# A change to a kernel

A Trainium2 kernel in raw Bass. Each change is traced through the code before it is run; then its result is given, and at the end why.

## The inputs

From the reference program:

~~~python
kernel_name = 'mk_adj_ffn_d1_adj_256_29fe9d'
_drawn_inputs = setup_inputs
def setup_inputs(seed: int = 0):
    np.random.seed(seed)
    _w = jnp.asarray
    def _rec_inputs():
        import jax
        import jax.numpy as jnp
        _gk = jax.random.key(seed)
        x = -0.0005207 + 1.001 * jax.random.normal(jax.random.fold_in(_gk, 1), (8192, 256), jnp.float32)
        _a = jax.random.bernoulli(jax.random.fold_in(_gk, 2), 0.000488281, (8192, 8192))
        adj = _a.astype(jnp.int32)
        return x, adj
    x, adj = _rec_inputs()
    def _L0_gnn_setup():
        import jax, jax.numpy as jnp
        import numpy as np
        ALPHA = 0.2
        MASK_VAL = -9000000000000000.0
        key = jax.random.key(seed)
        k1, k2, k3, k4 = jax.random.split(key, 4)
        N, Fin, Fout = (8192, 256, 256)
        h = jax.random.normal(k1, (N, Fin), dtype=jnp.float32)
        adj = jax.random.randint(k2, (N, N), 0, 2, dtype=jnp.int32)
        W = jax.random.normal(k3, (Fin, Fout), dtype=jnp.float32) * 0.06
        a = jax.random.normal(k4, (2 * Fout, 1), dtype=jnp.float32) * 0.06
        return {'h': h, 'adj': adj, 'W': W, 'a': a}
    _L0_gnn_all = _L0_gnn_setup()
    _L0_gnn_in = {k: v for k, v in _L0_gnn_all.items() if k in ('W', 'a', )}
    del _L0_gnn_all
    def _L0_ffn_setup():
        import jax, jax.numpy as jnp
        import numpy as np
        B, K, D = (512, 16, 256)
        E = 32
        H = int(D * 0.25)
        key = jax.random.key(seed)
        ks = jax.random.split(key, 7)
        d_rs = D ** (-0.5)
        h_rs = H ** (-0.5)
        x = jax.random.normal(ks[0], (B, K, D), dtype=jnp.float32)
        router_w = jax.random.uniform(ks[1], (E, D), jnp.float32, -d_rs, d_rs)
        router_b = jax.random.uniform(ks[2], (E,), jnp.float32, -d_rs, d_rs)
        W1 = jax.random.uniform(ks[3], (E, D, H), jnp.float32, -h_rs, h_rs)
        b1 = jax.random.uniform(ks[4], (E, H), jnp.float32, -h_rs, h_rs)
        W2 = jax.random.uniform(ks[5], (E, H, D), jnp.float32, -d_rs, d_rs)
        b2 = jax.random.uniform(ks[6], (E, D), jnp.float32, -d_rs, d_rs)
        return {'x': x, 'router_w': router_w, 'router_b': router_b, 'W1': W1, 'b1': b1, 'W2': W2, 'b2': b2}
    _L0_ffn_all = _L0_ffn_setup()
    _L0_ffn_in = {k: v for k, v in _L0_ffn_all.items() if k in ('router_w', 'router_b', 'W1', 'b1', 'W2', 'b2', )}
    del _L0_ffn_all
    return {
        "x": x,
        "adj": adj,
        "L0_gnn_W": _L0_gnn_in["W"],
        "L0_gnn_a": _L0_gnn_in["a"],
        "L0_ffn_router_w": _L0_ffn_in["router_w"],
        "L0_ffn_router_b": _L0_ffn_in["router_b"],
        "L0_ffn_W1": _L0_ffn_in["W1"],
        "L0_ffn_b1": _L0_ffn_in["b1"],
        "L0_ffn_W2": _L0_ffn_in["W2"],
        "L0_ffn_b2": _L0_ffn_in["b2"],
    }
def setup_inputs(seed=0):
    import zlib
    import numpy as np
    out = dict(_drawn_inputs(seed))
    spreads = {}
    factors = {'L0_ffn_b1': 6.415}
    for name, (base, spread) in spreads.items():
        noise = np.random.default_rng([zlib.crc32(name.encode()), seed]).standard_normal(out[name].shape)
        drawn = base * np.exp(spread * noise) if base else spread * noise
        out[name] = jnp.asarray(drawn.astype(out[name].dtype))
    for name, factor in factors.items():
        out[name] = (out[name] * factor).astype(out[name].dtype)
    return out
~~~

## The kernel

This version passes the check below. Parts that the changes do not touch are left out, as marked.

~~~python
import concourse.bass as bass
from concourse import mybir
from collections import namedtuple
from contextlib import ExitStack
P = 128
D = 256
DH = D // P
E = 32
H = 64
ROW = 260
Q = 4
TOP = 8
K = 16
KD = 5
KT = K - KD
GATHERS = KD + 1
RING = 12
STORES = 3
TAIL = 3
THIRDS = 3
# ... lines 21 to 23 left out
GROUP = 8
# ... lines 25 to 29 left out
Does = namedtuple("Does", "ahead search decode attend fetch prepare post place")
def gat_moe(nc, x, adj, gW, ga, rw, rb, W1, b1, W2, b2, out, table, region):
    f32, i32, u32 = mybir.dt.float32, mybir.dt.int32, mybir.dt.uint32
    bf16, f8 = mybir.dt.bfloat16, mybir.dt.float8e4
    ALU, ACT, AX = mybir.AluOpType, mybir.ActivationFunctionType, mybir.AxisListType
    N = x.shape[0]
    NS = N // P
    NG = NS // GROUP
    LAG = NG // 2
    C = N // Q
    WORDS = C // FOLD
# ... lines 41 to 43 left out
    DIGITS = (BASE ** PAIRS - 1) // (BASE - 1)
    NONE_WORD = 0.9375 - 2 * DIGITS
# ... lines 46 to 52 stand in the diff
            return ctx.enter_context(nc.sbuf_tensor(name, shape, dt))
        def ps(name, shape, dt=f32):
            return ctx.enter_context(nc.psum_tensor(name, shape, dt))
        def sem(name):
            return ctx.enter_context(nc.semaphore(name))
# ... lines 58 to 60 left out
        before = sb("before", [P, P], bf16)
# ... lines 62 to 77 left out
        minus_half = sb("minus_half", [P, GROUP])
# ... lines 79 to 97 left out
        diag = sb("diag", [P, 8, P])
# ... lines 99 to 101 left out
        s1 = sb("s1", [P, NS])
        s2 = sb("s2", [P, NS])
        raw_all = sb("raw_all", [P, THIRDS * 2 * C], i32)
# ... lines 105 to 122 left out
        slot_col = [sb(f"slot_col{i}", [P, KT]) for i in range(2)]
        slot_key = sb("slot_key", [P, 1])
        slot_pick = sb("slot_pick", [P, KT])
        slot_s = sb("slot_s", [P, KT])
        slot_p = sb("slot_p", [P, 1])
        begun = sb("begun", [P, P])
        to_slot = [sb(f"to_slot{i}", [P, P]) for i in range(2)]
        to_row = [sb(f"to_row{i}", [P, P]) for i in range(2)]
# ... lines 131 to 138 stand in the diff
        mx = sb("mx", [P, 1])
        nmx = sb("nmx", [P, 1])
# ... lines 141 to 143 left out
        table_rows_sb = [G_all[:, i * GROUP:(i + 1) * GROUP, :] for i in range(2)]
        hh = sb("hh", [P, D])
        um = sb("um", [P, D])
        ex = sb("ex", [P, D])
# ... lines 148 to 154 stand in the diff
        lmax = sb("lmax", [P, TOP])
        lidx = sb("lidx", [P, TOP], u32)
        ef = sb("ef", [P, 1])
        oh = sb("oh", [P, E], bf16)
        count = sb("count", [P, E])
# ... lines 160 to 166 stand in the diff
        le = sb("le", [P, E])
        le2 = sb("le2", [P, E])
# ... lines 169 to 173 left out
        scores = raw_all[:, 0:N].bitcast(f32)
# ... lines 175 to 180 left out
        free = raw_all[:, N:N + 2 * C].bitcast(f32)
        xb = [free[:, i * ROW:(i + 1) * ROW] for i in range(RING)]
# ... lines 183 to 191 left out
        psO = [ps(f"psO{i}", [P, 512]) for i in range(2)]
# ... lines 193 to 218 left out
        raw_in = [sem(f"raw_in{b}") for b in range(THIRDS)]
# ... lines 220 to 230 left out
        v_slot = sem("v_slot")
        v_slot_s = sem("v_slot_s")
# ... lines 233 to 239 stand in the diff
        v_diag = sem("v_diag")
        pe_o = sem("pe_o")
        a_h = sem("a_h")
        v_post = sem("v_post")
        v_place = sem("v_place")
        a_ex = sem("a_ex")
        pl_rs2 = sem("pl_rs2")
        pe_t2 = sem("pe_t2")
        a_x2 = sem("a_x2")
# ... lines 249 to 255 stand in the diff
        d_wh = sem("d_wh")
        d_v = sem("d_v")
# ... lines 258 to 262 left out
        xb_in = [sem(f"xb_in{i}") for i in range(RING)]
# ... lines 264 to 271 left out
        y_out = [sem(f"y_out{i}") for i in range(STORES)]
# ... lines 273 to 277 left out
        def groups(eng, step):
            for g in range(NG):
                step(g, g % 2, g // 2, g > 0, g + 1 < NG)
# ... lines 281 to 298 stand in the diff
                for u in range(u0, u1):
                    step(u, u % 2, does(u), divmod(u + first, THIRDS))
            def loop(u0, u1):
                assert u0 % 2 == 0 and (u1 - u0) % 6 == 0
                with eng.Fori(0, (u1 - u0) // 6) as i:
                    for c in range(6):
                        turn, rest = divmod(u0 + first + c, THIRDS)
                        step(i * 6 + (u0 + c), c % 2, does(u0), (i * 2 + turn, rest))
            peeled(0, 4)
            loop(4, NS - LAG - 2)
            peeled(NS - LAG - 2, NS + 2)
        def half_place(strip, h):
            turn, rest = strip
            n = 2 * rest + h
            return n % THIRDS, turn * 2 + n // THIRDS
# ... lines 314 to 322 left out
        def blocks_loop(eng, stages):
            def step(i, r, turn):
                for stage, lag in stages:
                    if not isinstance(i, int) or 0 <= i - lag < BLOCKS:
                        stage(i - lag, (r - lag) % RING, turn if lag <= r else turn - 1)
            eng.wait_ge(v_plan, PLAN_STEPS)
# ... lines 329 to 336 left out
            with eng.If(steps > TURNS * RING):
                for i in range(TURNS * RING, BLOCKS + TAIL):
                    step(i, i % RING, i // RING)
# ... lines 340 to 342 left out
        def _(sp):
            sp.dma_start(w_raw[:, :, :], gW.rearrange("(h p) n -> p h n", p=P)).then_inc(w_in, 16)
            def load_group(g, par, i):
# ... lines 346 to 348 left out
                sp.dma_start(x_sb[:, bass.ds(g * GROUP, GROUP), :],
                             x[bass.ds(g * GROUP * P, GROUP * P), :].rearrange("(r p) d -> p r d", p=P)
                             ).then_inc(xg_in[par], 16)
            def load_half(t, strip, h):
                b, count = half_place(strip, h)
                if not isinstance(t, int) or t or h:
                    sp.wait_ge(a_sg, t * Q + 2 * h)
                    sp.nop(nofuse=True)
                sp.dma_start(raw_all[:, b * 2 * C:(b + 1) * 2 * C], adj[bass.ds(t * P, P), h * 2 * C:(h + 1) * 2 * C]).then_inc(raw_in[b], 16)
            def load_strip(t, strip):
                for h in range(2):
                    load_half(t, strip, h)
            def group(g, par, i, behind, ahead):
                load_group(g, par, i)
                load_half(i, divmod(i, THIRDS), par)
            groups(sp, group)
            load_strip(LAG, divmod(LAG, THIRDS))
            def load_weights(part):
# ... lines 367 to 372 left out
                quarter = E // LAG
# ... lines 374 to 378 left out
            def load_pads(part):
                for e in range(part * E // LAG, (part + 1) * E // LAG):
                    at = e // 2 * SPAN + e % 2 * (SPAN - P)
                    sp.dma_start(region[at:at + P, :], pad_row[:, :]).then_inc(pad_out, 16)
            def step(u, par, do, strip):
                if do.ahead:
                    load_strip(u + LAG + 1, strip)
                if isinstance(u, int) and NS - LAG <= u < NS:
                    load_weights(u - NS + LAG)
                    load_pads(u - NS + LAG)
# ... lines 389 to 392 left out
            with sp.If(flag > 0):
                def dense(t, par):
                    with sp.Fori(0, NS) as b:
                        sp.wait_ge(d_v, t * DV_STRIP + b * DV_A + 1)
                        sp.nop(nofuse=True)
                        sp.dma_start(adj_block[:, :], adj[bass.ds(t * P, P), bass.ds(b * P, P)]).then_inc(d_in, 16)
                        sp.wait_ge(d_in, (t * NS + b) * 16 + 16)
                        sp.nop(nofuse=True)
                    with sp.Fori(0, NS) as b:
                        sp.wait_ge(d_v, t * DV_STRIP + NS * DV_A + 2 + b * 2 + 1)
                        sp.nop(nofuse=True)
                        sp.dma_start(G[0][:, 0, :], table[bass.ds(b * P, P), :]).then_inc(d_wh, 16)
# ... lines 405 to 407 left out
                    sp.nop(nofuse=True)
# ... lines 409 to 428 stand in the diff
                sp.nop(nofuse=True)
                sp.dma_start(xb[r][:, :], region[bass.ds(row, P), :]).then_inc(xb_in[r], 16)
            blocks_loop(sp, [(load_block, 0)])
        @block.gpsimd
        def _(pool):
# ... lines 434 to 436 left out
            pool.memset(minus_half[:, :], -0.5).then_inc(consts, 1)
# ... lines 438 to 467 left out
            def inverse_stds(g):
                pool.wait_ge(v_var, g + 1)
                pool.nop(nofuse=True)
                pool.tensor_tensor(rs[g % 2][:, :], ve[:, :], minus_half[:, :], ALU.pow).then_inc(pl_rs, 1)
# ... lines 472 to 474 left out
            pool.dma_start(region[NULL_ROW:NULL_ROW + P, :], pad_row[:, :]).then_inc(null_out, 16)
            last_row = pool.to_reg(N - 1)
            mean_row = pool.to_reg(N)
            last_region_row = pool.to_reg(NULL_ROW - 1)
# ... lines 479 to 501 left out
            pool.dma_start(table[N:N + 1, :], mean_sb[:, :]).then_inc(mean_out, 16)
# ... lines 503 to 506 left out
            pool.wait_ge(tab_out[1], 16 * GROUP // CHUNK * NG // 2)
# ... lines 508 to 551 stand in the diff
            flag = pool.value_load(flag_i[0:1, 0:1], min_val=0, max_val=4 * P)
            with pool.If(flag > 0):
                def dense(t, par):
                    inverse_std(t + NS, par)
                    scatter(t + NS, par)
                dense_strips(pool, dense)
                pool.wait_ge(v_plan, 2 * PLAN_STEPS)
            def store_block(b, r, turn):
                pool.wait_ge(v_y, b + 1 + RING)
                pool.nop(nofuse=True)
                pool.indirect_dma_start(
                    out=out[:, :], out_offset=bass.IndirectOffsetOnAxis(ap=tok[r % STORES][:, 0:1], axis=0),
                    in_=yb[r % STORES][:, :], in_offset=None, bounds_check=last_row, oob_is_err=False
                ).then_inc(y_out[r % STORES], 16)
            steps = blocks_loop(pool, [(store_block, TAIL)])
            with pool.If(steps > TURNS * RING):
                for k in range(STORES):
                    pool.wait_ge(y_out[k], 16 * ((BLOCKS + STORES - 1 - k) // STORES))
                    pool.nop(nofuse=True)
            with pool.If(steps < TURNS * RING + 1):
                rows_out = pool.value_load(steps_i[0:1, 1:2], min_val=16, max_val=16 * BLOCKS)
                for k in range(STORES):
# ... lines 574 to 576 left out
        def _(act):
# ... lines 578 to 594 left out
            def signs(t, par, q, strip, bytes=range(2)):
                b, count = half_place(strip, q // 2)
                act.wait_ge(raw_in[b], count * 16 + 16)
# ... lines 598 to 611 left out
            def attention_sum(w, par):
                act.wait_ge(pe_o, w + 3)
                act.wait_ge(v_post, w * VP + VP + 2)
                act.activation(hh[:, :], psO[par][:, 0:D], ACT.Copy, scale=rden[par][:, 0:1]).then_inc(a_h, 1)
# ... lines 616 to 625 left out
            def count_tail(u, par):
                act.wait_ge(pe_slot, u + 1)
                act.wait_ge(v_dec, u * VD + VD)
                with nc.allow_low_precision(reason="counts of at most 11 are exact"):
                    act.activation(tail_sign[par][:, :], keys[:, bass.ds(u, 1), KD:K].rearrange("p o k -> p (o k)"), ACT.Sign,
                                   accum_out=tails[:, bass.ds(u, 1)]).then_inc(a_tail, 1)
# ... lines 632 to 637 left out
            def step(u, par, do, strip):
                if do.post:
                    attention_sum(u - 1, 1 - par)
                if do.prepare:
                    count_tail(u + 2, par)
                if do.ahead:
                    signs(u + LAG + 1, 1 - par, 0, strip)
                if do.place:
                    transposes2(u - 2)
                if do.ahead:
                    signs(u + LAG + 1, 1 - par, 1, strip)
                if do.attend:
                    softmax_exp(u)
                if do.post:
                    elu_exp(u - 1)
                if do.ahead:
                    signs(u + LAG + 1, 1 - par, 2, strip)
                    signs(u + LAG + 1, 1 - par, 3, strip)
# ... lines 656 to 658 left out
            with act.If(flag > 0):
                def dense(t, par):
                    with act.Fori(0, NS) as b:
                        act.wait_ge(d_v, t * DV_STRIP + NS * DV_A + 2 + b * 2 + 1)
                        act.activation(diag[:, 1, :], scores[:, bass.ds(b * P, P)], ACT.Exp, bias=nmx[:, 0:1],
                                       accum_out=dsum[:, bass.ds(b, 1)]).then_inc(d_a, 1)
# ... lines 665 to 686 left out
            act.wait_ge(ffn_in, 16 * (2 + 3 * LAG))
# ... lines 688 to 690 left out
        def _(v):
# ... lines 692 to 695 left out
            v.sem_inc(v_y, RING)
# ... lines 697 to 702 left out
            for q in range(Q):
                v.memset(word_no[P // 2:P, q, :], q * C / 2 / UNIT)
            v.memset(most_words[:, :], NONE_WORD).then_inc(v_const, 1)
            v.memset(pad_row[:, 0:D + 2], 0.0)
# ... lines 707 to 718 stand in the diff
                v.wait_ge(pe_w, h + 1)
                v.tensor_copy(w_t[:, h, :], psT[:, 0:D]).then_inc(v_w, 1)
            for h in range(DH):
                v.tensor_copy(w_aug[:, h, 0:D], w_raw[:, h, :]).then_inc(v_w, 1)
            def search(t, q):
                v.wait_ge(pe_fold, t * 2 + q // 2 + 5)
                if q == 0 and (not isinstance(t, int) or t):
# ... lines 726 to 741 left out
            def decode_words(t):
                at = t * VD
                v.wait_ge(v_dec, at + 3)
                v.tensor_scalar(word_i[:, :], word16[:, :], float(4 * DIGITS), float(UNIT), ALU.add, ALU.mult).then_inc(v_dec, 1)
# ... lines 746 to 751 left out
            def decode_columns(t):
                at = t * VD
                v.wait_ge(v_dec, at + 6)
                v.scalar_tensor_tensor(out=code[:, :].rearrange("p (n r) -> p n r", r=FOLD),
                                       in0=bits[:, :, FOLD:FOLD + 1].to_broadcast([P, K, FOLD]), scalar=-2.0,
                                       in1=code_base[:, :, :], op0=ALU.mult, op1=ALU.add).then_inc(v_dec, 1)
            def decode_keys(t):
                at = t * VD
                v.wait_ge(v_dec, at + 7)
                v.scalar_tensor_tensor(out=key[:, :].rearrange("p (n r) -> p n r", r=FOLD), in0=bits[:, :, 0:FOLD], scalar=0.0,
                                       in1=code[:, :].rearrange("p (n r) -> p n r", r=FOLD),
                                       op0=ALU.is_gt, op1=ALU.mult).then_inc(v_dec, 1)
# ... lines 764 to 778 left out
            def decode_keep(t):
                at = t * VD
                v.wait_ge(v_dec, at + 11)
                v.tensor_copy(keys[:, bass.ds(t, 1), :], key16[:, :].unsqueeze(1)).then_inc(v_dec, 1)
            def x_rows(s):
                return x_sb[:, bass.ds(s, 1), :].rearrange("p o d -> p (o d)")
            def group_stats(g, par, i, r):
# ... lines 786 to 788 left out
                v.bn_stats(st[:, r, :], x_rows(g * GROUP + r)).then_inc(v_st, 1)
# ... lines 790 to 796 left out
            def table_rows(g, par, i, r):
# ... lines 798 to 804 left out
                v.tensor_scalar(table_rows_sb[par][:, r, 0:D + 2], psW[r % 2][:, 0:D + 2], rs[par][:, r:r + 1], None,
                                ALU.mult).then_inc(v_wh, 1)
                if r == GROUP - 1:
                    v.wait_ge(v_wh, g * GROUP + GROUP + 2)
                    v.tensor_copy(s2[:, bass.ds(g * GROUP, GROUP)], table_rows_sb[par][:, :, D])
                    v.tensor_copy(s1[:, bass.ds(g * GROUP, GROUP)], table_rows_sb[par][:, :, D + 1]).then_inc(v_s, 1)
            def prepare(g, par, i, behind, ahead):
# ... lines 812 to 847 left out
            for h in range(DH):
                v.wait_ge(pe_w, DH + 2)
                v.scalar_tensor_tensor(out=w_aug[:, h, :], in0=psW[1][:, 0:D + 2], scalar=-1.0 / D, in1=w_aug[:, h, :],
                                       op0=ALU.mult, op1=ALU.add).then_inc(v_w, 1)
# ... lines 852 to 854 left out
            for k in range(2):
                v.tensor_scalar(word_no[0:P // 2, :, k * half:(k + 1) * half],
                                slot_no[0:P // 2, 0:half].unsqueeze(1).to_broadcast([P // 2, Q, half]),
                                float(k * half), 1.0 / UNIT, ALU.add, ALU.mult).then_inc(v_fold_w, 1)
# ... lines 859 to 865 left out
            v.tensor_scalar(mean_sb[:, 0:D + 1], psL[0:1, 0:D + 1], 1.0 / N, None, ALU.mult).then_inc(v_wh, 1)
            v.wait_ge(rb_in, 16)
            v.wait_ge(v_s, NG)
            def indices(u, par):
                v.wait_ge(v_dec, u * VD + VD)
                v.tensor_scalar(idx[par][:, 0:KD], keys[:, bass.ds(u, 1), 0:KD].rearrange("p o k -> p (o k)"), -1.0, float(N),
                                ALU.mult, ALU.add).then_inc(v_idx, 1)
            def slots_of_rows(u, par):
# ... lines 874 to 878 left out
                if not isinstance(u, int) or u >= 2:
                    v.wait_ge(pe_slot_p, u - 1)
                v.scalar_tensor_tensor(out=to_slot[par][:, :], in0=slot_no[:, :], scalar=tail_row[par][:, KT + 1:KT + 2],
                                       in1=begun[:, :], op0=ALU.is_lt, op1=ALU.mult).then_inc(v_to_slot, 1)
            def rows_of_slots(u, par):
# ... lines 884 to 887 left out
                v.scalar_tensor_tensor(out=slot_col[par][:, :], in0=tail_no[:, :], scalar=slot_row[par][:, KT:KT + 1],
# ... lines 889 to 892 left out
                v.tensor_tensor_reduce(out=slot_pick[:, :], in0=slot_row[par][:, 0:KT], in1=slot_col[par][:, :], scale=1.0,
# ... lines 894 to 910 stand in the diff
                                       op0=ALU.add, op1=ALU.add).then_inc(v_sm, 1)
                v.wait_ge(v_sm, at + 3)
                v.scalar_tensor_tensor(out=ee[:, :], in0=sc[:, :], scalar=ALPHA, in1=sc[:, :],
                                       op0=ALU.mult, op1=ALU.max).then_inc(v_sm, 1)
                v.wait_ge(v_sm, at + 4)
                v.tensor_reduce(nmx[:, :], ee[:, :], AX.X, ALU.max, negate=True).then_inc(v_sm, 1)
            def row_weights(u, par):
                v.wait_ge(a_p, u + 1)
                v.reciprocal(rden[par][:, :], den[:, :])
                v.wait_ge(pe_o, u + 2)
                v.nop(nofuse=True)
                v.tensor_tensor(diag[:, 0:KD, :], ident[:, :].unsqueeze(1).to_broadcast([P, KD, P]),
                                pr[:, 0:KD].unsqueeze(2).to_broadcast([P, KD, P]), ALU.mult).then_inc(v_diag, 1)
            def slot_weights(u, par):
                v.wait_ge(pe_slot_p, u + 1)
                v.tensor_tensor_reduce(out=slot_pick[:, :], in0=psW[1][:, 0:KT], in1=slot_col[par][:, :], scale=1.0,
                                       scalar=0.0, op0=ALU.mult, op1=ALU.add, accum_out=slot_p[:, :]).then_inc(v_diag, 1)
                v.wait_ge(v_diag, 3 * u + 2)
                v.tensor_scalar(diag[:, KD, :], to_row[par][:, :], slot_p[:, 0:1], None, ALU.mult).then_inc(v_diag, 1)
# ... lines 930 to 936 left out
            def post_x1(w, par, rows, stored=None):
                v.wait_ge(v_post, w * VP + 2 * VP + 2)
                if stored is not None:
                    v.wait_ge(sc_out[par], stored)
                v.tensor_tensor(x1[par][:, 0:D], el[:, :], rows, ALU.add).then_inc(v_post, 1)
            def post_stats(w, par):
                v.wait_ge(v_post, w * VP + 2 * VP + 3)
                v.bn_stats(st2[:, :], x1[par][:, 0:D]).then_inc(v_post, 1)
            def post_mean(w, par):
                v.wait_ge(v_post, w * VP + 2 * VP + 4)
                v.nop(nofuse=True)
                v.bn_aggr(x1[par][:, D:D + 2], st2[:, :]).then_inc(v_post, 1)
            def post_variance(w, par, strip):
                v.wait_ge(v_post, w * VP + 2 * VP + 5)
                v.tensor_scalar(ve2[:, :], x1[par][:, D + 1:D + 2], EPS, None, ALU.add).then_inc(v_post, 1)
                v.tensor_copy(x1[par][:, D + 2:D + 3], token_no[:, bass.ds(strip, 1)]).then_inc(v_post, 1)
            def post_norm(w, par):
                v.wait_ge(pl_rs2, w + 1)
                v.tensor_scalar(xn2[:, :], x1[par][:, 0:D], x1[par][:, D:D + 1], x1[par][:, D + 1:D + 2],
                                ALU.subtract, ALU.mult).then_inc(v_post, 1)
# ... lines 957 to 970 left out
            def place_one_hot(w):
                v.wait_ge(v_place, w * VE + VE + 4)
                v.scalar_tensor_tensor(out=oh[:, :], in0=expert_no[:, :], scalar=ef[:, 0:1], in1=direction[:, :],
                                       op0=ALU.is_equal, op1=ALU.mult).then_inc(v_place, 1)
# ... lines 975 to 978 left out
            def place_pick(w):
# ... lines 980 to 991 stand in the diff
                post_min(w)
                post_elu(w)
                v.wait_ge(xr_in[par], loaded)
                post_x1(w, par, xr[par], stored)
                post_stats(w, par)
                post_mean(w, par)
                post_variance(w, par, strip)
                post_norm(w, par)
                place_logits(w)
                place_best(w)
                place_argmax(w)
                place_expert(w)
                place_one_hot(w)
                place_ranks(w)
                place_pick(w)
                place_position(w, par)
# ... lines 1008 to 1018 left out
                                       op0=ALU.is_gt, op1=ALU.add).then_inc(v_flag, 1)
            def half_up(u, par):
# ... lines 1021 to 1033 stand in the diff
                    search(t - 1, 3)
                    merge_first(t - 1)
# ... lines 1036 to 1042 stand in the diff
                if do.post:
                    post_min(w)
# ... lines 1045 to 1047 left out
                if do.attend:
                    row_weights(u, par)
                if do.post:
                    post_elu(w)
# ... lines 1052 to 1072 stand in the diff
                    decode_keep(t - 1)
                if do.prepare:
                    slots_of_rows(u + 2, par)
                if do.place:
                    place_logits(y)
                    place_best(y)
                    place_argmax(y)
# ... lines 1080 to 1090 stand in the diff
                    flag_sum()
            rounds(v, step)
# ... lines 1093 to 1098 left out
            def make_plan(done):
# ... lines 1100 to 1103 left out
                v.wait_ge(v_plan, planned(v.tensor_tensor(tokens[:, :], tokens[:, :], direction[:, :], ALU.mult)))
# ... lines 1105 to 1119 left out
                v.wait_ge(v_plan, planned(v.tensor_scalar(plan[:, 2:3], plan[:, 1:2], part_no[:, 0:1], -float(P), ALU.subtract, ALU.mult)))
# ... lines 1121 to 1127 left out
                v.wait_ge(v_plan, planned(v.tensor_scalar(plan[:, 5:6], plan[:, 0:1], float(E), float(NULL_ROW), ALU.is_ge, ALU.mult)))
                v.wait_ge(v_plan, planned(v.tensor_tensor(plan[:, 2:3], plan[:, 2:3], plan[:, 3:4], ALU.mult)))
# ... lines 1130 to 1132 left out
                v.wait_ge(v_plan, planned(v.tensor_scalar(steps_f[:, 0:1], sums[src][0:1, E - 1:E], float(TAIL), None, ALU.add)))
                v.wait_ge(v_plan, planned(v.tensor_scalar(turn_of[:, :], expert_no[0:1, :], float(RING), steps_f[:, 0:1],
# ... lines 1135 to 1137 left out
                v.wait_ge(v_plan, planned(v.tensor_scalar(steps_i[:, 1:2], steps_f[:, 1:2], 16.0 * RING / STORES,
                                                          -16.0 * TAIL / STORES, ALU.mult, ALU.add)))
                v.wait_ge(pe_plan, done + 1)
# ... lines 1141 to 1146 left out
            with v.If(flag > 0):
# ... lines 1148 to 1150 left out
                def dense(t, par):
                    A = t * DV_STRIP + 1
                    with v.Fori(0, NS) as b:
                        at = A + b * DV_A
                        v.tensor_scalar(diag[:, 0, :], ident[:, :], s2[:, bass.ds(b, 1)], None, ALU.mult).then_inc(d_v, 1)
                        v.wait_ge(d_in, (t * NS + b) * 16 + 16)
                        v.tensor_scalar(diag[:, 2, :], adj_block[:, :], 0.0, None, ALU.is_gt).then_inc(d_v, 1)
                        v.wait_ge(d_v, at + 2)
                        v.wait_ge(d_pe, t * 3 * NS + b + 1)
                        v.tensor_scalar(diag[:, 3, :], psC[:, 0:P], s1[:, bass.ds(t, 1)], None, ALU.add).then_inc(d_v, 1)
                        v.tensor_scalar(diag[:, 4, :], diag[:, 2, :], -1.0, -MASK_VAL, ALU.add, ALU.mult).then_inc(d_v, 1)
                        v.wait_ge(d_v, at + 4)
                        v.scalar_tensor_tensor(out=diag[:, 5, :], in0=diag[:, 3, :], scalar=ALPHA, in1=diag[:, 3, :],
                                               op0=ALU.mult, op1=ALU.max).then_inc(d_v, 1)
                        v.wait_ge(d_v, at + 5)
                        v.tensor_tensor(diag[:, 6, :], diag[:, 5, :], diag[:, 2, :], ALU.mult).then_inc(d_v, 1)
                        v.wait_ge(d_v, at + 6)
                        v.tensor_tensor(scores[:, bass.ds(b * P, P)], diag[:, 6, :], diag[:, 4, :], ALU.add).then_inc(d_v, 1)
# ... lines 1169 to 1172 left out
                    v.tensor_scalar(nmx[:, :], mx[:, :], -1.0, None, ALU.mult)
                    v.memset(dacc[:, :], 0.0).then_inc(d_v, 1)
                    with v.Fori(0, NS) as b:
                        v.wait_ge(d_pe, t * 3 * NS + NS + b * 2 + 1)
                        v.tensor_copy(diag[:, 7, :], psT[:, 0:P]).then_inc(d_v, 1)
                        v.wait_ge(d_pe, t * 3 * NS + NS + b * 2 + 2)
                        v.tensor_tensor(dacc[:, :], dacc[:, :], psO[0][:, 0:D], ALU.add).then_inc(d_v, 1)
                    v.wait_ge(d_v, at + 2 + 2 * NS)
# ... lines 1181 to 1187 stand in the diff
                v.wait_ge(xb_in[r], turn * 16 + 16)
                if not isinstance(b, int) or b >= 2:
                    v.wait_ge(pe_xb, b - 1)
                v.tensor_scalar(xnb[r % 2][:, :], xb[r][:, 0:D], xb[r][:, D:D + 1], xb[r][:, D + 1:D + 2],
                                ALU.subtract, ALU.mult).then_inc(v_xb, 1)
            def block_rows(b, r, turn):
                v.wait_ge(pe_y, b + 1)
                if not isinstance(b, int) or b >= STORES:
                    v.wait_ge(y_out[r % STORES], turn * (16 * RING // STORES) + r // STORES * 16)
                v.tensor_copy(tok[r % STORES][:, :], xb[r][:, D + 2:D + 3])
                v.scalar_tensor_tensor(out=yb[r % STORES][:, :], in0=psO[r % 2][:, 0:D], scalar=0.0, in1=xb[r][:, 0:D],
# ... lines 1199 to 1201 left out
        def _(pe):
            pe.sem_inc(pe_xT, 2)
            pe.sem_inc(pe_wh, 2)
            pe.sem_inc(pe_o, 2)
# ... lines 1206 to 1289 left out
            def tail_ends(u):
# ... lines 1291 to 1294 left out
                pe.matmul(psW[0][:, D:D + 1], before[:, :], tails[:, bass.ds(u, 1)], start=True, stop=True)
                pe.matmul(psW[0][:, D + 1:D + 2], upto[:, :], tails[:, bass.ds(u, 1)], start=True, stop=True).then_inc(pe_ends, 1)
# ... lines 1297 to 1302 left out
            def tail_scores(u, par):
                pe.wait_ge(v_slot_s, u + 1)
                if not isinstance(u, int) or u:
                    pe.wait_ge(v_diag, u * 3 - 1)
                pe.nop(nofuse=True)
                pe.matmul(psW[1][:, 0:KT], to_row[par][:, :], slot_s[:, :], start=True, stop=True).then_inc(pe_row_s, 1)
            def tail_weights(u, par):
# ... lines 1310 to 1323 stand in the diff
                pe.nop(nofuse=True)
                for h in range(DH):
# ... lines 1326 to 1345 left out
                pe.matmul(psW[0][0:1, P:P + NS], ones_b[:, 0:1], tails[:, :], start=True, stop=True).then_inc(pe_flag, 1)
# ... lines 1347 to 1353 stand in the diff
                    tail_ends(u + 2)
                if do.search:
                    fold(u + LAG, par, 0)
                if do.ahead:
                    keep_busy(u, par, 2)
                if do.attend:
                    tail_weights(u, par)
# ... lines 1361 to 1367 stand in the diff
                    fold(u + LAG, par, 1)
                if do.prepare:
                    tail_slots(u + 2, par)
                if do.place:
                    ranks(u - 2)
                if do.post:
                    post_transposes(u - 1)
                if do.ahead:
                    keep_busy(u + 1, 1 - par, 9)
                if isinstance(u, int) and u == NS:
                    flag_counts()
            rounds(pe, step)
            def plan_rows(done):
                pe.wait_ge(v_plan, done * PLAN_STEPS + PLAN_ROWS)
# ... lines 1382 to 1388 left out
            with pe.If(flag > 0):
                def dense(t, par):
                    with pe.Fori(0, NS) as b:
                        pe.wait_ge(d_v, t * DV_STRIP + 1 + b * DV_A + 1)
                        pe.matmul(psC[:, 0:P], ones_f[:, :], diag[:, 0, :], start=True, stop=True).then_inc(d_pe, 1)
                    with pe.Fori(0, NS) as b:
                        pe.wait_ge(d_a, t * NS + b + 1)
                        pe.transpose(psT[:, 0:P], diag[:, 1, :], ident[:, :]).then_inc(d_pe, 1)
                        pe.wait_ge(d_v, t * DV_STRIP + 1 + NS * DV_A + 2 + 2 * b + 1)
                        pe.wait_ge(d_wh, (t * NS + b) * 16 + 16)
                        pe.matmul(psO[0][:, 0:D], diag[:, 7, :], G[0][:, 0, 0:D], start=True, stop=True).then_inc(d_pe, 1)
# ... lines 1400 to 1416 left out
            def block_output(b, r, turn):
                e = pe.value_load(plan_i[0:1, bass.ds(b + P, 1)], min_val=0, max_val=E - 1)
                pe.wait_ge(a_hT, b + 1)
                pe.wait_ge(v_y, b + RING - 1)
# ... lines 1421 to 1423 left out
            pe.wait_ge(ffn_in, 16 * (2 + 3 * LAG))
# ... lines 1425 to 1427 left out
def kernel(**inputs):
# ... lines 1429 to 1437 left out
    N = arrays["in_x"].shape[0]
# ... lines 1439 to 1443 left out
~~~

## The check

Each version is built for the chip and then run in the instruction-level simulator with its race detector on. The run must end, and the outputs must be finite and agree with the reference within bounds. A version can fail by a data race, a semaphore race, a deadlock, NaN or inf, wrong values, a read of memory that it has not written, or a refusal by the build. The simulator fills memory that was never written with NaN and refuses most reads of bytes that still belong to an earlier tile.

## Change 1, to the kernel above

~~~diff
--- before.py
+++ after.py
@@ -46,7 +46,7 @@
     SPAN = N + 2 * P
     BLOCKS = NS + E - 1
     NULL_ROW = E // 2 * SPAN
-    assert RING % STORES == 0 and RING % 2 == 0 and TAIL % STORES == 0 and 2 * GROUP >= GROUP + GATHERS and BLOCKS // RING <= E and LAG % 2 == 0 and NS % (2 * GROUP) == 0 and NS >= LAG + 4 and 3 * RING <= BLOCKS <= P
+    assert RING % STORES == 0 and RING % 2 == 0 and TAIL % STORES == 0 and THIRDS * GATHERS >= 2 * GROUP and BLOCKS // RING <= E and LAG % 2 == 0 and NS % (2 * GROUP) == 0 and NS >= LAG + 4 and 3 * RING <= BLOCKS <= P
     ctx = ExitStack()
     with ctx:
         def sb(name, shape, dt=f32):
@@ -131,8 +131,8 @@
         most_tail = sb("most_tail", [1, 1])
         most_words = sb("most_words", [P, Q])
         idx = [sb(f"idx{i}", [P, GATHERS], u32) for i in range(2)]
-        G_all = sb("G_all", [P, 2 * GROUP, ROW])
-        G = [G_all[:, i * GROUP:i * GROUP + GATHERS, :] for i in range(2)]
+        G_all = sb("G_all", [P, THIRDS * GATHERS, ROW])
+        G = [G_all[:, i * GATHERS:(i + 1) * GATHERS, :] for i in range(THIRDS)]
         sc = sb("sc", [P, K])
         pen = sb("pen", [P, K])
         ee = sb("ee", [P, K])
@@ -148,7 +148,7 @@
         el = sb("el", [P, D])
         st2 = sb("st2", [P, 6])
         ve2 = sb("ve2", [P, 1])
-        x1 = [sb(f"x1{i}", [P, ROW]) for i in range(2)]
+        x1 = [sb(f"x1{i}", [P, ROW]) for i in range(THIRDS)]
         xn2 = sb("xn2", [P, D])
         xT2 = sb("xT2", [P, DH, P])
         lg = sb("lg", [P, E])
@@ -160,7 +160,7 @@
         c2 = sb("c2", [P, E])
         c3 = sb("c3", [P, E])
         posf = sb("posf", [P, 1])
-        posu = [sb(f"posu{i}", [P, 1], u32) for i in range(2)]
+        posu = [sb(f"posu{i}", [P, 1], u32) for i in range(THIRDS)]
         nbi = sb("nbi", [P, E], i32)
         nbj = sb("nbj", [P, E], i32)
         cum = [sb(f"cum{i}", [P, E // 2 + E]) for i in range(3)]
@@ -233,7 +233,7 @@
         v_tail_idx = sem("v_tail_idx")
         pe_row_s = sem("pe_row_s")
         pe_slot_p = sem("pe_slot_p")
-        gat = [sem(f"gat{i}") for i in range(2)]
+        gat = [sem(f"gat{i}") for i in range(THIRDS)]
         null_out = sem("null_out")
         v_sm = sem("v_sm")
         a_p = sem("a_p")
@@ -249,7 +249,7 @@
         pe_lg = sem("pe_lg")
         pe_cum = sem("pe_cum")
         xr_in = [sem(f"xr_in{i}") for i in range(2)]
-        sc_out = [sem(f"sc_out{i}") for i in range(2)]
+        sc_out = [sem(f"sc_out{i}") for i in range(THIRDS)]
         v_flag = sem("v_flag")
         pe_flag = sem("pe_flag")
         d_in = sem("d_in")
@@ -281,18 +281,24 @@
         def does(u):
             return Does(ahead=u + LAG + 1 < NS, search=u + LAG < NS, decode=u + LAG - 1 < NS, attend=u < NS, fetch=u + 1 < NS, prepare=u + 2 < NS,
                         post=1 <= u < NS + 1, place=2 <= u < NS + 2)
+        def third(slot, d):
+            turn, rest = slot
+            return turn + (rest + d) // THIRDS, (rest + d) % THIRDS
+        def strips_of_third(k):
+            return (NS + THIRDS - 1 - k) // THIRDS
         def rounds(eng, step):
             def peeled(u0, u1):
                 for u in range(u0, u1):
-                    step(u, u % 2, does(u))
+                    step(u, u % 2, divmod(u, THIRDS), does(u))
             def loop(u0, u1):
-                if u1 > u0:
-                    with eng.Fori(u0 // 2, u1 // 2) as i:
-                        for par in range(2):
-                            step(i * 2 + par, par, does(u0))
+                assert u0 % 2 == 0 and (u1 - u0) % 6 == 0
+                with eng.Fori(0, (u1 - u0) // 6) as i:
+                    for c in range(6):
+                        turn, rest = divmod(u0 + c, THIRDS)
+                        step(i * 6 + (u0 + c), c % 2, (i * 2 + turn, rest), does(u0))
             peeled(0, 4)
             loop(4, NS - LAG - 2)
-            peeled(max(4, NS - LAG - 2), NS + 2)
+            peeled(NS - LAG - 2, NS + 2)
         def rounds_of_six(eng, step):
             first = LAG + 1
             def peeled(u0, u1):
@@ -409,20 +415,18 @@
                     sp.dma_start(xr[par], x[bass.ds(t * P, P), :]).then_inc(xr_in[par], 16)
                 dense_strips(sp, dense)
                 sp.wait_ge(v_plan, 2 * PLAN_STEPS)
-                sp.wait_ge(sc_out[0], 16 * NS)
-                sp.nop(nofuse=True)
-                sp.wait_ge(sc_out[1], 16 * NS)
-                sp.nop(nofuse=True)
+                for par in range(2):
+                    sp.wait_ge(sc_out[par], 16 * strips_of_third(par) + 8 * NS)
+                    sp.nop(nofuse=True)
             sp.wait_ge(v_plan, PLAN_STEPS)
             sp.nop(nofuse=True)
             sp.wait_ge(pad_out, 16 * E)
             sp.nop(nofuse=True)
             sp.wait_ge(null_out, 16)
             sp.nop(nofuse=True)
-            sp.wait_ge(sc_out[0], 8 * NS)
-            sp.nop(nofuse=True)
-            sp.wait_ge(sc_out[1], 8 * NS)
-            sp.nop(nofuse=True)
+            for k in range(THIRDS):
+                sp.wait_ge(sc_out[k], 16 * strips_of_third(k))
+                sp.nop(nofuse=True)
             def load_block(b, r, turn):
                 row = sp.value_load(plan_i[0:1, bass.ds(b, 1)], min_val=0, max_val=NULL_ROW)
                 sp.wait_ge(v_y, b + 1)
@@ -508,44 +512,46 @@
             pool.nop(nofuse=True)
             pool.wait_ge(mean_out, 16)
             pool.nop(nofuse=True)
-            def gather(par, k0, k1, done):
+            def gather(buf, par, k0, k1):
                 for k in range(k0, k1):
                     pool.indirect_dma_start(
-                        out=G[par][:, k, :], out_offset=None, in_=table[:, :],
+                        out=G[buf][:, k, :], out_offset=None, in_=table[:, :],
                         in_offset=bass.IndirectOffsetOnAxis(ap=idx[par][:, k:k + 1], axis=0),
-                        bounds_check=mean_row if k == 0 else last_row, oob_is_err=False).then_inc(done[par], 16)
-            def gather_waits(u, par):
+                        bounds_check=mean_row if k == 0 else last_row, oob_is_err=False).then_inc(gat[buf], 16)
+            def gather_edges(u, par, buf):
                 pool.wait_ge(v_idx, u + 1)
                 pool.nop(nofuse=True)
-                pool.wait_ge(pe_o, u + 1)
+                if not isinstance(u, int) or u >= THIRDS:
+                    pool.wait_ge(pe_o, u)
+                    pool.nop(nofuse=True)
+                gather(buf, par, 0, KD)
+            def gather_tail(u, par, buf):
+                pool.wait_ge(v_tail_idx, u + 1)
                 pool.nop(nofuse=True)
-            def inverse_std(w, par):
+                gather(buf, par, KD, GATHERS)
+            def inverse_std(w, buf):
                 pool.wait_ge(v_post, w * VP + 2 * VP + 6)
                 pool.nop(nofuse=True)
-                pool.tensor_tensor(x1[par][:, D + 1:D + 2], ve2[:, :], minus_half[:, 0:1], ALU.pow).then_inc(pl_rs2, 1)
-            def scatter(w, par):
+                pool.tensor_tensor(x1[buf][:, D + 1:D + 2], ve2[:, :], minus_half[:, 0:1], ALU.pow).then_inc(pl_rs2, 1)
+            def scatter(w, buf):
                 pool.wait_ge(v_place, w * VE + VE + VE)
                 pool.nop(nofuse=True)
                 pool.indirect_dma_start(
-                    out=region[:, :], out_offset=bass.IndirectOffsetOnAxis(ap=posu[par][:, 0:1], axis=0),
-                    in_=x1[par][:, :], in_offset=None, bounds_check=last_region_row, oob_is_err=False
-                ).then_inc(sc_out[par], 16)
-            def gather_tail(u, par):
-                pool.wait_ge(v_tail_idx, u + 1)
-                pool.nop(nofuse=True)
-                gather(par, KD, GATHERS, gat)
-            gather_waits(0, 0)
-            gather(0, 0, KD, gat)
-            gather_tail(0, 0)
-            def step(u, par, do):
+                    out=region[:, :], out_offset=bass.IndirectOffsetOnAxis(ap=posu[buf][:, 0:1], axis=0),
+                    in_=x1[buf][:, :], in_offset=None, bounds_check=last_region_row, oob_is_err=False
+                ).then_inc(sc_out[buf], 16)
+            gather_edges(0, 0, 0)
+            gather_tail(0, 0, 0)
+            gather_edges(1, 1, 1)
+            def step(u, par, slot, do):
                 if do.fetch:
-                    gather_waits(u + 1, 1 - par)
-                    gather(1 - par, 0, KD, gat)
-                    gather_tail(u + 1, 1 - par)
+                    gather_tail(u + 1, 1 - par, third(slot, 1)[1])
+                if do.prepare:
+                    gather_edges(u + 2, par, third(slot, 2)[1])
                 if do.post:
-                    inverse_std(u - 1, 1 - par)
+                    inverse_std(u - 1, third(slot, -1)[1])
                 if do.place:
-                    scatter(u - 2, par)
+                    scatter(u - 2, third(slot, -2)[1])
             rounds(pool, step)
             pool.wait_ge(v_flag, 6)
             pool.nop(nofuse=True)
@@ -707,12 +713,14 @@
             v.memset(pad_row[:, D + 2:ROW], NO_TOKEN)
             v.memset(pen[:, :], 0.0)
             v.memset(row_total[:, :], 0.0)
-            v.memset(G_all[:, :, D + 2:ROW], 0.0)
+            v.memset(G_all[:, 0:2 * GROUP, D + 2:ROW], 0.0)
+            v.memset(G_all[:, 2 * GROUP:THIRDS * GATHERS, :], 0.0)
             for i in range(3):
                 v.memset(cum[i][:, :], 0.0)
             v.memset(mean_sb[:, :], 0.0)
+            for k in range(THIRDS):
+                v.memset(x1[k][:, :], 0.0)
             for par in range(2):
-                v.memset(x1[par][:, :], 0.0)
                 v.memset(w1_b[par][:, :], 0.0)
             v.memset(slot_s[:, :], 0.0).then_inc(v_const, 1)
             for h in range(DH):
@@ -894,17 +902,18 @@
                                        scalar=0.0, op0=ALU.mult, op1=ALU.add, accum_out=slot_key[:, :]).then_inc(v_slot, 1)
                 v.wait_ge(v_slot, at + 4)
                 v.tensor_scalar(idx[par][:, KD:KD + 1], slot_key[:, :], -1.0, float(N), ALU.mult, ALU.add).then_inc(v_tail_idx, 1)
-            def slot_scores(u, par, i16):
-                v.wait_ge(gat[par], i16)
+            def slot_scores(u, par, slot):
+                turn, buf = slot
+                v.wait_ge(gat[buf], turn * (16 * GATHERS) + 16 * GATHERS)
                 v.wait_ge(pe_row_s, u)
-                v.tensor_scalar(slot_s[:, :], slot_col[par][:, :], G[par][:, KD, D:D + 1], None, ALU.mult).then_inc(v_slot_s, 1)
+                v.tensor_scalar(slot_s[:, :], slot_col[par][:, :], G[buf][:, KD, D:D + 1], None, ALU.mult).then_inc(v_slot_s, 1)
             def penalties(u):
                 v.tensor_scalar(pen[:, 1:K], keys[:, bass.ds(u, 1), 1:K].rearrange("p o k -> p (o k)"), 0.0,
                                 MASK_VAL / ALPHA, ALU.is_equal, ALU.mult).then_inc(v_sm, 1)
-            def softmax(u, par):
+            def softmax(u, buf):
                 at = u * VS
                 v.wait_ge(v_sm, at + 1)
-                v.scalar_tensor_tensor(out=sc[:, 0:KD], in0=G[par][:, 0:KD, D], scalar=s1[:, bass.ds(u, 1)], in1=pen[:, 0:KD],
+                v.scalar_tensor_tensor(out=sc[:, 0:KD], in0=G[buf][:, 0:KD, D], scalar=s1[:, bass.ds(u, 1)], in1=pen[:, 0:KD],
                                        op0=ALU.add, op1=ALU.add).then_inc(v_sm, 1)
                 v.wait_ge(pe_row_s, u + 1)
                 v.scalar_tensor_tensor(out=sc[:, KD:K], in0=psW[1][:, 0:KT], scalar=s1[:, bass.ds(u, 1)], in1=pen[:, KD:K],
@@ -980,12 +989,13 @@
                 v.wait_ge(v_place, w * VE + VE + 7)
                 v.tensor_tensor_reduce(out=c3[:, :], in0=c2[:, :], in1=oh[:, :], scale=1.0, scalar=0.0,
                                        op0=ALU.mult, op1=ALU.add, accum_out=posf[:, :]).then_inc(v_place, 1)
-            def place_position(w, par):
+            def place_position(w, buf):
                 v.wait_ge(v_place, w * VE + VE + 8)
-                v.scalar_tensor_tensor(out=posu[par][:, :], in0=posf[:, :], scalar=-1.0, in1=posf[:, :],
+                v.scalar_tensor_tensor(out=posu[buf][:, :], in0=posf[:, :], scalar=-1.0, in1=posf[:, :],
                                        op0=ALU.mult, op1=ALU.max).then_inc(v_place, 1)
             slots_of_rows(0, 0)
             indices(0, 0)
+            indices(1, 1)
             rows_of_slots(0, 0)
             slots_of_rows(1, 1)
             def post_all(w, par, loaded, stored, strip):
@@ -1021,13 +1031,16 @@
                 return (u - par) * 8 + 16
             def half_done(w, par):
                 return (w - par) * 8
-            def step(u, par, do):
+            def step(u, par, slot, do):
                 t, w, y = u + LAG, u - 1, u - 2
+                reused, buf = third(slot, -1)
                 if do.fetch:
-                    indices(u + 1, 1 - par)
                     rows_of_slots(u + 1, 1 - par)
                 if do.attend:
-                    slot_scores(u, par, half_up(u, par) * GATHERS)
+                    slot_scores(u, par, slot)
+                if do.prepare:
+                    indices(u + 2, par)
+                if do.attend:
                     penalties(u)
                 if do.decode:
                     search(t - 1, 2)
@@ -1036,7 +1049,7 @@
                     merge_rest(t - 1)
                     merge_second(t - 1)
                 if do.attend:
-                    softmax(u, par)
+                    softmax(u, slot[1])
                 if do.decode:
                     decode_words(t - 1)
                     decode_bits(t - 1)
@@ -1052,21 +1065,21 @@
                 if do.decode:
                     decode_first(t - 1)
                 if do.post:
-                    post_x1(w, 1 - par, x_rows(w), None if isinstance(w, int) and w < 2 else half_done(w, 1 - par))
+                    post_x1(w, buf, x_rows(w), None if isinstance(w, int) and w < THIRDS else reused * 16)
                 if do.attend:
                     slot_weights(u, par)
                 if do.decode:
                     decode_rest(t - 1)
                 if do.post:
-                    post_stats(w, 1 - par)
+                    post_stats(w, buf)
                 if do.decode:
                     decode_second(t - 1)
                 if do.post:
-                    post_mean(w, 1 - par)
+                    post_mean(w, buf)
                 if do.search:
                     search(t, 0)
                 if do.post:
-                    post_variance(w, 1 - par, w)
+                    post_variance(w, buf, w)
                 if do.search:
                     search(t, 1)
                 if do.decode:
@@ -1080,11 +1093,11 @@
                     place_expert(y)
                     place_one_hot(y)
                 if do.post:
-                    post_norm(w, 1 - par)
+                    post_norm(w, buf)
                 if do.place:
                     place_ranks(y)
                     place_pick(y)
-                    place_position(y, par)
+                    place_position(y, third(slot, -2)[1])
                 if isinstance(u, int) and u == NS - 1:
                     flag_parts()
                 if isinstance(u, int) and u == NS:
@@ -1181,7 +1194,7 @@
                     v.tensor_reduce(den[:, :], dsum[:, :], AX.X, ALU.add)
                     v.drain()
                     v.reciprocal(rden[0][:, :], den[:, :]).then_inc(d_v, 1)
-                    post_all(t + NS, par, half_up(t, par), half_done(t, par) + 8 * NS, t)
+                    post_all(t + NS, par, half_up(t, par), half_done(t, par) + 16 * strips_of_third(par), t)
                 dense_strips(v, dense)
                 make_plan(1)
             def block_norm(b, r, turn):
@@ -1310,14 +1323,14 @@
                 pe.wait_ge(a_p, u + 1)
                 pe.nop(nofuse=True)
                 pe.matmul(psW[1][:, 0:KT], to_slot[par][:, :], pr[:, KD:K], start=True, stop=True).then_inc(pe_slot_p, 1)
-            def weighted_sum(u, par):
+            def weighted_sum(u, par, buf):
                 pe.wait_ge(v_diag, 3 * u + 1)
                 pe.wait_ge(a_h, u + 1)
                 pe.nop(nofuse=True)
                 for k in range(KD):
-                    pe.matmul(psO[par][:, 0:D], diag[:, k, :], G[par][:, k, 0:D], start=(k == 0), stop=False)
+                    pe.matmul(psO[par][:, 0:D], diag[:, k, :], G[buf][:, k, 0:D], start=(k == 0), stop=False)
                 pe.wait_ge(v_diag, 3 * u + 3)
-                pe.matmul(psO[par][:, 0:D], diag[:, KD, :], G[par][:, KD, 0:D], start=False, stop=True).then_inc(pe_o, 1)
+                pe.matmul(psO[par][:, 0:D], diag[:, KD, :], G[buf][:, KD, 0:D], start=False, stop=True).then_inc(pe_o, 1)
             def post_transposes(w):
                 pe.wait_ge(v_post, w * VP + 2 * VP + 8)
                 pe.wait_ge(a_x2, w + 1)
@@ -1347,7 +1360,7 @@
             for u in range(2):
                 tail_ends(u)
                 tail_slots(u, u)
-            def step(u, par, do):
+            def step(u, par, slot, do):
                 if do.attend:
                     tail_scores(u, par)
                 if do.prepare:
@@ -1361,7 +1374,7 @@
                 if do.ahead:
                     keep_busy(u, par, 4)
                 if do.attend:
-                    weighted_sum(u, par)
+                    weighted_sum(u, par, slot[1])
                 if do.place:
                     logits(u - 2)
                 if do.search:
~~~

### Trace

**1. Hunks in order.**
- The assert becomes `THIRDS * GATHERS >= 2 * GROUP`.
- `G_all` grows from 16 to 18 rows of 260 fp32; `G` becomes three views of six rows.
- `x1`, `posu`, `gat` and `sc_out` grow from two to three.
- `third` and `strips_of_third` are new. `rounds` passes `slot` and unrolls by six.
- The SP waits on `sc_out` are recounted.
- On Pool, `gather_edges` and `gather_tail` are split, edges now run two strips ahead, and the `pe_o` wait drops by one.
- The DVE memsets cover the new rows and the third `x1`.
- `slot_scores` and `softmax` take the new buffer, and `indices` moves to u+2, after `slot_scores`. The post and place calls take a third.
- The dense path gets new `sc_out` totals.
- The PE `weighted_sum` takes `buf`.

**2. Constants and loop shape.** N=8192 gives NS=64, NG=8, LAG=4. The asserted 3·6=18 is at least 16. `loop(4, 58)` has 54 strips, and 54 % 6 = 0, so there are 9 trips. In trip i, c=0 is u=6i+4 and `divmod(4,3)` is (1,1), so the slot is (2i+1, 1); 3(2i+1)+1 = 6i+4, which agrees. For c=5, u=6i+9 and the slot is (2i+3, 0), which agrees. Parity c%2 matches because 4 and 6i are even. `does(4)` holds up to u=57: `ahead` needs 57+5<64, true. The peel is 58 to 65. `third((2,0),-1)` gives (1,2), strip 5 for u=6: correct. The callers of `rounds` shown are Pool, DVE and PE, and all three steps take `slot`; SP and Activation steps take `strip` from `rounds_of_six`.

**3. Who writes the new G rows first?** The views are rows 0–5, 6–11 and 12–17. `table_rows_sb` writes columns 0:258 of rows 0–15, and `v.memset(G_all[:, 0:2 * GROUP, D + 2:ROW], 0.0)` covers the remaining two columns. Rows 16 and 17 get `v.memset(G_all[:, 2 * GROUP:THIRDS * GATHERS, :], 0.0)`. This matters because an index of N with `last_row` skips its row and leaves the old bytes. At first use a skip in `G[2]` at k=4 or 5 leaves zeros, later it may leave the row of an earlier gather; both are finite, so a zero weight times them is zero. No NaN arises there.

**4. Can the first gathers hit table rows still in use?** `gather_edges` for strips 0, 1 and 2 takes no `pe_o` wait. Pool first waits `tab_out[1]` in full; the matching wait for the other parity is presumably among lines left out, and those did not change. The DVE reads for `s1` and `s2` precede `v.wait_ge(v_s, NG)`, which precedes `indices(0, 0)`, and Pool waits `v_idx`. Rows 12–15 belong to parity 1 and rows 0–7 to parity 0, all covered by the same whole-phase waits. Closed for the printed part.

**5. Is the weaker `pe_o` wait enough?** `pe.sem_inc(pe_o, 2)` starts the count at 2, so after `weighted_sum(k)` it is k+3. Strip u reuses the buffer of u−3 and needs u. The code has `pool.wait_ge(pe_o, u)`. For u=3, in Pool step 1, it waits for 3, the completion of `weighted_sum(0)`. In the middle, u=32 waits for 32, strip 29. At the end, u=63 waits for 63, strip 60. The other readers of that buffer are `slot_scores` and `softmax` on DVE. `row_weights(u-3)` waits `a_p`, which follows that softmax, and `weighted_sum` waits `v_diag`, so `pe_o` orders those reads too. `gather_tail` writes row KD later in the same Pool stream, after its strip's edge wait.

**6. `gat` counts.** Each strip adds 5·16 on edges and 16 on the tail: 96. DVE waits `turn * (16 * GATHERS) + 16 * GATHERS`. Strip 0 waits 96 on `gat[0]`, strip 3 waits 192 on `gat[0]`, strip 62 (slot (20,2)) waits 2016 on `gat[2]`, strip 63 (slot (21,0)) waits 2112 on `gat[0]`. Could gathers of a later strip fill the count early, the hazard the Trainium skill's DMA page describes for two DMAs sharing a semaphore? Strip u+3 starts only after `weighted_sum(u)`, which follows the wait for strip u. The wait also takes every increment of its strip, so no partial sum serves.

**7. `idx` still has two copies with more lookahead.** `indices(u + 2, par)` overwrites `idx[par][:, 0:KD]`, read by the gathers of strip u. It stands after `slot_scores(u, par, slot)`, whose wait needs all six gathers of strip u complete. Before the rounds, `indices(1, 1)` touches the other copy. `rows_of_slots(u+1)` writes column KD of `idx[1-par]` while the edges of u+1 may still read columns 0–4: disjoint bytes. Its older reader, the tail gather of u−1, finished before `slot_scores(u-1)` passed.

**8. Are the keys ready for `indices(u+2)`?** It waits `v_dec` at (u+3)·VD. Step u−1 decodes strip u−1+3 = u+2 through `decode_keep`, so DVE does not wait on its own future. At u=0, strip 2 must come from the prelude, whose lines are left out; step 0 decodes strip 3 and nothing else produces 2, and `slots_of_rows(u + 2, par)` and `count_tail(2)` need it then as well. `v_idx` totals 2+62=64, equal to the largest Pool wait.

**9. Deadlock over the new Pool order.** Pool step u waits `v_tail_idx` u+2 (DVE start of step u), then `v_idx` u+3 (DVE after `slot_scores(u)`), then `pe_o` u+2 (PE step u−1), then `v_post` for u−1. DVE `slot_scores(u)` needs `gather_tail(u)`, first in Pool step u−1. DVE `post_norm(u-1)` needs `inverse_std`, after Pool waits that DVE already met earlier in the step. In step 0, `gather_tail(0)` and `gather_edges(1)` are issued before it. At u=62 only the tail of 63 is fetched. No cycle.

**10. `x1`, `posu` and `sc_out`.** Strip w goes to third w%3. In step u=4, w=3, `third((1,1),-1)` = (1,0), so `post_x1` waits `sc_out[0]` ≥ 16, scatter 0. At w=63 it is (21,0): 336, the 21 scatters of strips 0 to 60. Integer w of 0 to 2 skip the wait, and `x1` is fresh. `place_position(y)` reuses the `posu` of y−3; `post_x1(y)`, one step earlier, waited for that scatter. Pool `inverse_std(u-1)` uses the same third as DVE, and `scatter(u-2)` matches `third(slot, -2)`. All of x1[2] is memset, so columns 258 and 259 are defined when scattered.

**11. Totals.** `strips_of_third` gives 22, 21, 21, sum 64. SP waits 352, 336, 336, which are reached exactly. On the dense path each parity adds 32 scatters, 512 = 8·NS; the base `16 * strips_of_third(par)` is already complete at t=0 and 1. With about 4 edges per row that branch should stay untaken, and its arithmetic holds in either case.

**12. Operands and space.** The new operands keep their dtypes, memories and engines. `reused*16` is an affine expression over the loop register, as `half_done` was. Growth is 2080 + 1040 bytes plus a small `posu`; the total cannot be formed from the printed lines. Two semaphores are added.

**13. Weighing.** No fault followed from any step. The riskiest new access is the edge gather into a buffer two strips ahead, closed by `pool.wait_ge(pe_o, u)` with the count starting at 2; next is `indices(u + 2, par)` on a two-deep `idx`, closed by its place after `slot_scores`. Remaining doubt lies in the unseen SBUF total and omitted lines. A pass is forecast.

Verdict before the run: it passes the check (chance of passing: 88 in 100).

### Result

The version passed the check. It also gave the right result on a Trainium2 chip.

## Why change 1 passed

A near version failed with a data race:

~~~text
RaceCondition: Single-core race (core 0)
WRITE(posu1) without proper synchronization with prior op READ(posu1) that updates sc_out1 to 336, but this WRITE only waited on sc_out1 >= 320.
Prior Instruction I-1915 :  PL DMACopy out=[dt.float32@regions_set:[[260, 135296], [1, 260]]] in=[dt.float32@x11_set:[[260, 128], [1, 260]], dt.uint32@posu1_set:[[1, 128], [1, 1]], R[Pool_val_135167_1243]] queue=qPoolDynamic mode=Copy oob_is_err=False cce_op=AluOpType.bypass single_packet=False ant_dge_precooked=False  update:S[sc_out1]+=16
[cut]
~~~

From that version to this one (the hunks that bear on the fault; 2 others are left out):

~~~diff
--- before.py
+++ after.py
@@ -161,5 +161,5 @@
         c3 = sb("c3", [P, E])
         posf = sb("posf", [P, 1])
-        posu = [sb(f"posu{i}", [P, 1], u32) for i in range(2)]
+        posu = [sb(f"posu{i}", [P, 1], u32) for i in range(THIRDS)]
         nbi = sb("nbi", [P, E], i32)
         nbj = sb("nbj", [P, E], i32)
@@ -534,9 +534,9 @@
                 pool.nop(nofuse=True)
                 pool.tensor_tensor(x1[buf][:, D + 1:D + 2], ve2[:, :], minus_half[:, 0:1], ALU.pow).then_inc(pl_rs2, 1)
-            def scatter(w, par, buf):
+            def scatter(w, buf):
                 pool.wait_ge(v_place, w * VE + VE + VE)
                 pool.nop(nofuse=True)
                 pool.indirect_dma_start(
-                    out=region[:, :], out_offset=bass.IndirectOffsetOnAxis(ap=posu[par][:, 0:1], axis=0),
+                    out=region[:, :], out_offset=bass.IndirectOffsetOnAxis(ap=posu[buf][:, 0:1], axis=0),
                     in_=x1[buf][:, :], in_offset=None, bounds_check=last_region_row, oob_is_err=False
                 ).then_inc(sc_out[buf], 16)
@@ -552,5 +552,5 @@
                     inverse_std(u - 1, third(slot, -1)[1])
                 if do.place:
-                    scatter(u - 2, par, third(slot, -2)[1])
+                    scatter(u - 2, third(slot, -2)[1])
             rounds(pool, step)
             pool.wait_ge(v_flag, 6)
@@ -990,7 +990,7 @@
                 v.tensor_tensor_reduce(out=c3[:, :], in0=c2[:, :], in1=oh[:, :], scale=1.0, scalar=0.0,
                                        op0=ALU.mult, op1=ALU.add, accum_out=posf[:, :]).then_inc(v_place, 1)
-            def place_position(w, par):
+            def place_position(w, buf):
                 v.wait_ge(v_place, w * VE + VE + 8)
-                v.scalar_tensor_tensor(out=posu[par][:, :], in0=posf[:, :], scalar=-1.0, in1=posf[:, :],
+                v.scalar_tensor_tensor(out=posu[buf][:, :], in0=posf[:, :], scalar=-1.0, in1=posf[:, :],
                                        op0=ALU.mult, op1=ALU.max).then_inc(v_place, 1)
             slots_of_rows(0, 0)
@@ -1098,5 +1098,5 @@
                     place_ranks(y)
                     place_pick(y)
-                    place_position(y, par)
+                    place_position(y, third(slot, -2)[1])
                 if isinstance(u, int) and u == NS - 1:
                     flag_parts()
~~~

Scatters are asynchronous, so each buffer a scatter reads may be rewritten only once that scatter is known complete, which this kernel takes from that scatter's full `sc_out` count. The only printed wait for this in the normal rounds is in `post_x1`: strip w waits for `reused * 16`, the scatters of its own third through strip w−3. That frees `x1` of the same third, and, where `posu` is also kept by thirds, the `posu` that strip w itself will write.

The near version kept `posu` by parity (`range(2)`, `posu[par]`) while counting scatters by thirds. Its `posu` was therefore reused after two strips, while the wait of the strip itself reaches back three. In steps 4 to 64 the next strip's wait still covered the reuse: `post_x1(u-1)` stands before `place_position(u-2)` in step u and waits for the scatter of strip u−4, the last reader of that `posu`. Step 65 places strip 63 with `do.post` false, so that cover is missing there.

The message fits exactly. `sc_out1` reaching 336 is its 21st scatter, strip 61, which reads `posu1`. The next odd strip, 63, writes `posu1` again. DVE's last wait on `sc_out1` was 320, from `post_x1` of strip 61, and it covers strips up to 58. The wait of strip 63 is on `sc_out[0]`.

Here `posu[buf]` has three copies. Strip 63 writes `posu[0]`, last read by strip 60's scatter. `post_x1` of strip 63 waited for `sc_out[0]` at 336, 21 scatters, one step before `place_position` on the same engine. The deciding rule, a write needs a wait that covers the earlier read, comes from the message; the counts come from the code.

The trace in hindsight. The forecast was right. Step 10 decided it: `place_position(y)` reuses the copy of y−3, and `post_x1(y)` has already waited for that scatter. The near run broke exactly this pairing. Step 13 ranked the edge gather as riskiest, but step 10 had closed the real place. Recounted: waits of 2016 and 2112 on `gat`, 336 at w=63, totals 352, 336 and 336, and 64 for `v_idx` all hold. 

Step 4 (`tab_out[0]`), step 8 (the prelude's strip 2), step 11 (the flag's condition) and step 12 (the space total) rested on left-out lines or a guess. The pass settles the space and the prelude for this run; whether the dense branch ran is not shown.

To carry over. When a buffer's scatter semaphore changes from two copies to three, check that every operand the scatter reads, its index tile included, rotates with the same period as the count that the rewriter waits on.
